# A change to a kernel

A Trainium2 kernel in raw Bass. Each change is traced through the code before it is run; then its result is given, and at the end why.

## The inputs

From the reference program:

~~~python
kernel_name = 'mk_macaron_d1_jaxref_r4_6a38c8'
~~~

The reference program's inputs, by name, type and shape:

~~~text
L0_attn_resid: float32 [2, 1024, 1024]
L0_attn_Wq: float32 [1024, 1024]
L0_attn_Wk: float32 [1024, 256]
L0_attn_Wv: float32 [1024, 256]
L0_attn_Wo: float32 [1024, 1024]
L0_ffn_gate_w: float32 [8, 1024]
L0_ffn_base_w: float32 [1024, 1024]
L0_ffn_base_b: float32 [1024]
L0_ffn_lora_A: float32 [8, 16, 1024]
L0_ffn_lora_B: float32 [8, 1024, 16]
~~~

## The kernel

This version passes the check below. Parts that the changes do not touch are left out, as marked.

~~~python
from contextlib import ExitStack
import numpy as np
import concourse.bass as bass
from concourse import mybir
F32 = mybir.dt.float32
F32R = mybir.dt.float32r
BF16 = mybir.dt.bfloat16
U32 = mybir.dt.uint32
ALU = mybir.AluOpType
ACT = mybir.ActivationFunctionType
P = 128
B, T, D = 2, 1024, 1024
N = B * T
KC = D // P
NT = N // P
# ... lines 16 to 21 left out
WIDE = D + ER + E
EPS = 1e-5
ROUTE = 10
NEG = -1.0e30
NQ = T // P
# ... lines 27 to 32 stand in the diff
def row_keys(i, c):
    return min(HALF, (i + 1) * P - c * HALF)
def row_maximum(dve, item, src, score_mask, row_max, part_max):
    _, i, g, c = item
    keys = row_keys(i, c)
# ... lines 38 to 42 left out
    return dve.tensor_tensor_reduce(out=src[:, 0:keys], in0=src[:, 0:keys], in1=mask, scale=1.0,
                                    scalar=part_max[:, g, own] if c else -3.0e38, op0=ALU.add, op1=ALU.max, accum_out=out)
def split_products(pe, out, stat_hi, stat_lo, mov_hi, mov_lo, start, stop):
    pe.matmul(out, stat_hi, mov_hi, start=start, stop=False)
    pe.matmul(out, stat_hi, mov_lo, start=False, stop=False)
    return pe.matmul(out, stat_lo, mov_hi, start=False, stop=stop)
# ... lines 49 to 54 stand in the diff
    return {"wt": pair("wt", [P, KC, WIDE]),
            "bt": pair("bt", [P, D])}
def flat(tile):
    return tile[:, :, :].rearrange("p c n -> p (c n)") if len(tile.shape) == 3 else tile[:, :]
# ... lines 59 to 64 stand in the diff
            return ctx.enter_context(nc.sbuf_tensor(f"{name}_{n}", shape, dt))
        def sem(n):
            return ctx.enter_context(nc.semaphore(f"{name}_{n}"))
        x_ring = sb("x_ring", [P, 4, D], F32)
        fw = ffn_weights(nc, ctx, name)
        (wt_hi, wt_lo), (bt_hi, bt_lo) = fw["wt"], fw["bt"]
        if prep:
            early = prep["early"]
            raw = flat(early)
# ... lines 74 to 77 left out
            wq_raw = sb("wq_raw", [P, 2, PIECE], F32)
            wq_hi, wq_lo = prep["wq"]
        if attn:
            wo_hi, wo_lo = attn["wo"]
# ... lines 82 to 87 stand in the diff
        mv = sb("mv", [P, 2], F32)
        std = sb("std", [P, 1], F32)
        rstd = sb("rstd", [P, 1], F32)
        eps = sb("eps", [P, 1], F32)
# ... lines 92 to 107 left out
        ps = attn["ps"] if attn else ctx.enter_context(nc.psum_tensor(f"{name}_ps", [P, 8, HALF], F32))
        hT_ps = ps[:, 0:2, :].rearrange("p a (c n) -> p (a c) n", n=P)
        PARTS = [slice(0, 400), slice(400, 800), slice(800, D)]
        def part_ps(part, par):
            return ps[:, 2 + part + (par if part == 2 else 0), 0:PARTS[part].stop - PARTS[part].start]
        def gl_ps(par, a, z):
            at = D - PARTS[2].start
            return ps[:, 4 + par, at + a:at + z]
# ... lines 116 to 118 left out
        last_lora_ps = ps[:, 1, 0:D - PARTS[2].start]
        pair_ps = [[ps[:, 2, 0:400], ps[:, 3, 0:400], ps[:, 4, 0:WIDE - 800]],
                   [ps[:, 6, 0:400], ps[:, 7, 0:400], ps[:, 5, 0:WIDE - 800]]]
        def added_ps(part, t, par):
            if prep and isinstance(t, int) and t == 1:
                return pair_ps[1][part] if part < 2 else ps[:, 2, 0:D - PARTS[2].start]
            return part_ps(part, par) if part < 2 else last_lora_ps
        def turned_low(t):
            return ps[:, 3, 0:P] if prep and isinstance(t, int) and t == 1 else lowT_ps
        def raw_view(c):
            if c == 3:
                return flat(x_ring[:, 2:4, :])[:, 0:WIDE]
# ... lines 131 to 134 left out
        if prep:
# ... lines 136 to 142 left out
        if attn:
# ... lines 144 to 148 left out
        passed = sem("passed")
        const_loaded = sem("const_loaded")
        if prep:
# ... lines 152 to 154 left out
        bias_loaded = sem("bias_loaded")
        w_hi_done = sem("w_hi_done")
        w_lo_done = sem("w_lo_done")
        ln_step = sem("ln_step")
# ... lines 159 to 164 stand in the diff
        route = sem("route")
        exp_done = sem("exp_done")
        low_ready = sem("low_ready")
        low_turned = sem("low_turned")
        lowT_hi_done = sem("lowT_hi_done")
        lowT_lo_done = sem("lowT_lo_done")
        ffn_done = sem("ffn_done")
        ffn_added = sem("ffn_added")
        last_added = sem("last_added")
        bias_ready = sem("bias_ready")
        bias_added = sem("bias_added")
        stored = [sem(f"stored{s}") for s in range(4)]
        def x_wait(eng, i, u):
# ... lines 178 to 183 stand in the diff
            eng.dma_start(half_bias[:], base_b.rearrange("(a n) -> a n", a=1).broadcast_to([P, D])).then_inc(bias_loaded, 16)
        def load_ctx(eng, t, par):
            eng.dma_start(ctxT[par][:, 1, :, :].bitcast(F32), attn["ctx"][bass.ds(t, 1), :, :, :].rearrange("t c p n -> p (t c) n")).then_inc(ctx_loaded[par], 16)
        def run_tiles(eng, step):
            for u in range(2 if prep else 0, 4):
                step(0, u, u, 3)
            with eng.Fori(1, NT // 4 - 1, 1) as i:
                for u in range(4):
                    step(i, 4 * i + u, u, 3)
            for u in range(4):
                step(NT // 4 - 1, NT - 4 + u, u, 3 - u)
        def early_tile(t):
            return t - (NT - 4) if prep and isinstance(t, int) and t >= NT - 4 else None
# ... lines 197 to 200 left out
        def _(sp):
            if attn:
                for loaded in ctx_loaded:
                    sp.sem_inc(loaded, 16)
            load_x(sp, 0, 0)
            if attn:
                load_ctx(sp, 2, 0)
                load_x(sp, 1, 1)
            if prep:
                for c in range(KC + 1):
# ... lines 211 to 216 left out
                    if c < KC:
                        sp.dma_start(raw_view(c), prep["ffn_w"][c, :, :]).then_inc(chunk_loaded[c], 16)
                    else:
                        sp.dma_start(raw_view(c)[:, 0:D], prep["ffn_bt"]).then_inc(chunk_loaded[c], 16)
# ... lines 221 to 223 left out
            if attn:
                for c in range(KC):
                    if c == 5:
                        load_x(sp, 2, 2)
                    sp.dma_start(wt_lo[:, c, :].bitcast(F32), attn["ffn_w"][c, :, :]).then_inc(chunk_loaded[c], 16)
                sp.dma_start(bt_lo[:].bitcast(F32), attn["ffn_bt"]).then_inc(chunk_loaded[KC], 16)
                load_bias(sp)
# ... lines 231 to 236 stand in the diff
                    load_ctx(sp, t + 3, (u + 1) % 2)
                if more >= 3:
                    s = (u + 3) % 4
                    sp.wait_ge(stored[s], (i + (u + 3) // 4) * 16 + (16 if s == 3 else 0))
# ... lines 241 to 246 stand in the diff
                    sp.dma_start(wq_raw[:, u % 2, :], prep["Wq"][bass.ds((2 * i + u // 2) * P, P), (u % 2) * PIECE:(u % 2 + 1) * PIECE]).then_inc(wq_loaded[u % 2], 16)
# ... lines 248 to 256 stand in the diff
            run_tiles(sp, step)
            for s in range(4):
                sp.wait_ge(stored[s], 16 * (NT // 4) + (16 if s == 3 and not prep else 0))
            if prep:
                sp.wait_ge(copy_stored, 16 * (1 + NT))
        @block.gpsimd
        def _(pool):
            pool.memset(eps[:], EPS).then_inc(eps_set, 1)
            pool.sem_inc(stored[3], 16)
            def add_bias(i, u):
                pool.wait_ge(h_ready, 4 * i + u + 1)
                pool.tensor_tensor(x_ring[:, u, :], x_ring[:, u, :], half_bias[:], ALU.add).then_inc(bias_added, 1)
            def low_wq(i, u):
                pool.wait_ge(wq_hi_done, 4 * i + (u + 1))
                pool.tensor_tensor(wq_piece(1, i, u), wq_raw[:, u % 2, :], wq_piece(0, i, u).bitcast(F32),
                                   ALU.subtract).then_inc(wq_lo_done, 1)
            if attn:
                pool.wait_ge(hT_lo_done, 2)
            pool.wait_ge(bias_loaded, 16)
            pool.tensor_scalar(half_bias[:], half_bias[:], 0.5, None, ALU.mult).then_inc(bias_ready, 1)
            pool.wait_ge(bias_ready, 1)
            if prep:
                pool.wait_ge(low_ready, 1)
            add_bias(0, 0)
            if prep:
                pool.wait_ge(low_ready, 2)
            add_bias(0, 1)
            for u in range(4):
                if u >= 2:
                    add_bias(0, u)
                if prep:
                    low_wq(0, u)
            with pool.Fori(1, NT // 4, 1) as i:
                for u in range(4):
                    add_bias(i, u)
                    if prep:
                        low_wq(i, u)
        @block.tensor
        def _(pe):
            pe.sem_inc(ffn_added, 3)
            pe.sem_inc(low_turned, 1)
            pe.sem_inc(lowT_lo_done, 1)
            pe.sem_inc(ffn_done, 1)
            if attn:
                pe.sem_inc(wo_done, 2)
            if prep:
# ... lines 303 to 306 left out
            def turn_h(t):
                pe.wait_ge(h_ready, t + 1)
                pe.wait_ge(hT_lo_done, t)
                if not isinstance(t, int) or t > 0:
                    pe.wait_ge(lowT_lo_done, t)
                    pe.wait_ge(ffn_added, 3 * t)
                for c in range(KC):
                    last = pe.transpose(hT_ps[:, c, :], h[:, c * P:(c + 1) * P], ident[:])
                last.then_inc(h_turned, 1)
            def base(t, par, part, landing=False):
                cols = slice(PARTS[part].start, WIDE if part == 2 else PARTS[part].stop)
                out = ps[:, 2 + part + (par if part == 2 else 0), 0:cols.stop - cols.start]
                if part < 2:
                    pe.wait_ge(ffn_added, 3 * t + part + 1)
                else:
                    pe.wait_ge(hT_lo_done, t + 1)
                    if not isinstance(t, int) or t > 0:
                        pe.wait_ge(ffn_added, 3 * t)
                for c in range(KC):
                    if landing:
                        pe.wait_ge(w_lo_done, c + 1)
                    last = split_products(pe, out, hT_hi[:, par, c, :], hT_lo[:, par, c, :],
# ... lines 329 to 331 left out
            def pair_chunk(t, c, parts):
                pe.wait_ge(hT_lo_done, t + 1)
                pe.wait_ge(w_lo_done, c + 1)
                for part in parts:
                    cols = slice(PARTS[part].start, WIDE if part == 2 else PARTS[part].stop)
                    last = split_products(pe, pair_ps[t][part], hT_hi[:, t, c, :], hT_lo[:, t, c, :],
                                          wt_hi[:, c, cols], wt_lo[:, c, cols], c == 0, part == 2 and c == KC - 1)
                    if part == 2 and c == KC - 1:
# ... lines 340 to 350 stand in the diff
                    out = added_ps(part, t, par)
                    split_products(pe, out, lowT_hi[:], lowT_lo[:], bt_hi[:, cols], bt_lo[:, cols],
                                   part == 2, True).then_inc(ffn_done, 1)
            def project(t, u, banks, added):
                par = u % 2
                pe.wait_ge(ctx_lo_done, t + 1)
                for half in range(2):
# ... lines 358 to 360 left out
                    for c in range(KC):
                        last = split_products(pe, banks[:, half, :], ctxT[par][:, 0, c, :], ctxT[par][:, 1, c, :],
                                              wo_hi[:, c, cols], wo_lo[:, c, cols], c == 0, c == KC - 1)
                    last.then_inc(wo_done, 1)
            if attn:
                project(1, 1, wo_ps, None)
                turn_h(0)
                project(2, 2, first_ps, 2 + 1)
            else:
                turn_h(0)
            if prep:
# ... lines 372 to 374 left out
                turn_h(1)
# ... lines 376 to 388 left out
                turn_low(0, True)
# ... lines 390 to 396 left out
                pe.wait_ge(ffn_added, 6)
                turn_low(1, False)
                turn_h(2)
                lora(1, 1)
                base(2, 0, 2)
            else:
# ... lines 403 to 412 stand in the diff
                lora(t, u % 2)
                if more >= 1:
                    base(t + 1, (u + 1) % 2, 2)
            run_tiles(pe, step)
            if prep:
                for _ in range(WARM):
                    pe.transpose(hT_ps[:, 0, :], ident[:], ident[:])
        @block.scalar
        def _(act):
            def high_weight(c):
                act.wait_ge(chunk_loaded[c], 16)
                if c < KC:
                    act.activation(wt_hi[:, c, :], raw_view(c), ACT.Copy, scale=0.5).then_inc(w_hi_done, 1)
                else:
                    act.activation(bt_hi[:], raw_view(c)[:, 0:D], ACT.Copy, scale=2.0).then_inc(w_hi_done, 1)
# ... lines 428 to 430 left out
            def high_lowT(t):
                act.wait_ge(low_turned, t + 2)
                act.activation(lowT_hi[:], turned_low(t), ACT.Copy).then_inc(lowT_hi_done, 1)
            def high_wq(i, u):
# ... lines 435 to 442 stand in the diff
            if prep:
                act.dma_start(ident[:], consts["identity"]).then_inc(ident_loaded, 16)
            act.wait_ge(eps_set, 1)
            def high_landed(c):
                act.wait_ge(chunk_loaded[c], 32)
                if c < KC:
                    act.activation(wt_hi[:, c, :], wt_lo[:, c, :].bitcast(F32), ACT.Copy, scale=0.5).then_inc(w_hi_done, 1)
                else:
                    act.activation(bt_hi[:], bt_lo[:].bitcast(F32), ACT.Copy, scale=2.0).then_inc(w_hi_done, 1)
            def high_ctx(i, t, u):
                act.wait_ge(ctx_loaded[u % 2], (2 * i + u // 2) * 16 + 16)
                act.activation(ctxT[u % 2][:, 0, :, :], ctxT[u % 2][:, 1, :, :].bitcast(F32), ACT.Copy).then_inc(ctx_hi_done, 1)
            if prep:
                act.activation(spare[:], eps[:], ACT.Sqrt)
            deviation(0)
            if prep:
# ... lines 459 to 462 left out
                deviation(1)
# ... lines 464 to 468 left out
                deviation(2)
                gap_exp(0)
                high_lowT(0)
                deviation(3)
                gap_exp(1)
                high_lowT(1)
# ... lines 475 to 477 left out
            else:
# ... lines 479 to 482 left out
                high_landed(2)
                high_landed(3)
                deviation(1)
                for c in range(4, KC + 1):
# ... lines 487 to 497 stand in the diff
                if early_tile(t) is not None:
                    act.wait_ge(early_step, 4 * u + 3)
                    act.activation(early_std[:], early_mv[:, 1:2], ACT.Sqrt, bias=eps[:, 0:1]).then_inc(early_std_ready, 1)
                if prep:
# ... lines 502 to 504 left out
        def _(dve):
            def low_weight(c):
                dve.wait_ge(w_hi_done, c + 1)
                if c < KC:
                    dve.scalar_tensor_tensor(wt_lo[:, c, :], raw_view(c), 0.5, wt_hi[:, c, :].bitcast(F32),
                                             ALU.mult, ALU.subtract).then_inc(w_lo_done, 1)
                else:
                    dve.scalar_tensor_tensor(bt_lo[:], raw_view(c)[:, 0:D], 2.0, bt_hi[:].bitcast(F32),
                                             ALU.mult, ALU.subtract).then_inc(w_lo_done, 1)
            def moments(i, t, u):
                x = x_ring[:, u % 4, :]
                if attn is None:
                    x_wait(dve, i, u)
                else:
                    dve.wait_ge(wo_added, 2 * t + 4)
                for half in range(2):
                    dve.bn_stats(stats[:, half, :], x[:, half * HALF:(half + 1) * HALF]).then_inc(ln_step, 1)
                wait_apart(dve, ln_step, 4 * t + 2, passed)
                dve.bn_aggr(mv[:], stats[:, :, :].rearrange("p a b -> p (a b)")).then_inc(ln_step, 1)
            def normalize(t, u):
# ... lines 525 to 535 stand in the diff
                wait_apart(dve, gl_done, t + 1, passed)
                dve.max(top[:], logits).then_inc(route, 1)
                wait_apart(dve, route, ROUTE * t + 1, passed)
                dve.max_index(top_idx[:], top[:], logits).then_inc(route, 1)
                dve.tensor_tensor(gap[:], top[:, 1:2], top[:, 0:1], ALU.subtract).then_inc(route, 1)
# ... lines 541 to 547 left out
                dve.tensor_tensor(w2[:], expgap[:], w1[:], ALU.mult).then_inc(route, 1)
                dve.tensor_scalar(wf1[:], expert[:], idx_f[:, 0:1], w1[:, 0:1], ALU.is_equal, ALU.mult).then_inc(route, 1)
                dve.wait_ge(route, ROUTE * t + 8)
                dve.tensor_scalar(wf2[:], expert[:], idx_f[:, 1:2], w2[:, 0:1], ALU.is_equal, ALU.mult).then_inc(route, 1)
# ... lines 552 to 555 left out
                dve.tensor_tensor(low_s[:].rearrange("p (e r) -> p e r", r=R),
                                  gl_ps(par, 0, ER).rearrange("p (e r) -> p e r", r=R),
                                  w_full[:].broadcast_to([P, E, R]), ALU.mult).then_inc(low_ready, 1)
            def add_projection(i, t, u, banks=wo_ps):
                x_wait(dve, i, u)
                for half in range(2):
                    cols = slice(half * HALF, (half + 1) * HALF)
                    dve.wait_ge(wo_done, 2 * t + half + 1)
                    dve.tensor_tensor(x_ring[:, u % 4, cols], banks[:, half, :], x_ring[:, u % 4, cols],
                                      ALU.add).then_inc(wo_added, 1)
            def early_norm(j):
                tile = early[:, j, :]
# ... lines 568 to 570 left out
                wait_apart(dve, early_step, 4 * j + 2, passed)
# ... lines 572 to 575 left out
                dve.tensor_scalar(tile, tile, early_mv[:, 0:1], early_rstd[:, 0:1], ALU.subtract, ALU.mult)
            def layer_norm(i, t, u):
                moments(i, t, u)
                normalize(t, u)
            def low_landed(c):
                dve.wait_ge(w_hi_done, c + 1)
                lo, hi, scale = (wt_lo[:, c, :], wt_hi[:, c, :], 0.5) if c < KC else (bt_lo[:], bt_hi[:], 2.0)
                dve.scalar_tensor_tensor(lo, lo.bitcast(F32), scale, hi.bitcast(F32), ALU.mult, ALU.subtract).then_inc(w_lo_done, 1)
            def low_ctx(t, u):
                dve.wait_ge(ctx_hi_done, t - 1)
                hi, lo = ctxT[u % 2][:, 0, :, :].bitcast(F32), ctxT[u % 2][:, 1, :, :]
                dve.tensor_tensor(lo, lo.bitcast(F32), hi, ALU.subtract).then_inc(ctx_lo_done, 1)
            if attn:
# ... lines 589 to 591 left out
            def low_lowT(t):
                dve.wait_ge(lowT_hi_done, t + 1)
                dve.tensor_tensor(lowT_lo[:], turned_low(t), lowT_hi[:].bitcast(F32), ALU.subtract).then_inc(lowT_lo_done, 1)
            def add_ffn(t, u):
                dve.wait_ge(bias_added, t + 1)
                dve.wait_ge(gl_done, t + 1)
                dve.tensor_tensor(x_ring[:, u, PARTS[2]], part_ps(2, u % 2), x_ring[:, u, PARTS[2]],
                                  ALU.add).then_inc(last_added, 1)
                for part, cols in enumerate(PARTS):
                    dve.wait_ge(ffn_done, 3 * t + (part + 2))
                    if part == 2:
                        dve.wait_ge(last_added, t + 1)
                    dve.tensor_tensor(x_ring[:, u, cols], added_ps(part, t, u % 2), x_ring[:, u, cols],
                                      ALU.add).then_inc(ffn_added, 1)
            layer_norm(0, 0, 0)
            if prep:
# ... lines 608 to 618 left out
                layer_norm(0, 2, 2)
                dve.wait_ge(const_loaded, CONSTS)
                routing(0, 0)
                moments(0, 3, 3)
                low_lowT(0)
                routing(1, 1)
                add_ffn(0, 0)
# ... lines 626 to 631 stand in the diff
                low_ctx(2, 2)
                low_landed(1)
                low_hT(0, 0)
                add_projection(0, 1, 1)
# ... lines 636 to 641 stand in the diff
                low_landed(KC)
# ... lines 643 to 658 stand in the diff
def qkv_stage(nc, x_src, wq, early, heads, v_out, w, consts, ident, scr, x_stored, v_stored):
    NCH = T // HALF
    TC = HALF // P
    KV = NKV * DH
    WRAW = 2
    ROW_FROM, ROW_SLOTS, PER_O = 2, 4, 6
    NO = KC + KV // P
    with ExitStack() as ctx:
        def sb(n, shape, dt):
            return ctx.enter_context(nc.sbuf_tensor(f"qkv_{n}", shape, dt))
        def sem(n):
            return ctx.enter_context(nc.semaphore(f"qkv_{n}"))
        wq_hi, wq_lo = wq
        hT = sb("hT", [P, 2, KC, HALF], F32R)
        hT_hi, hT_lo = [[heads[:, part, :, :], hT[:, part, :, :]] for part in range(2)]
# ... lines 674 to 676 left out
        x_ring = early[:, 0:2, :]
        h = early[:, 2, :]
        stats = sb("stats", [P, 2, 6], F32)
        mv = sb("mv", [P, 2], F32)
        std = sb("std", [P, 1], F32)
        rstd = sb("rstd", [P, 1], F32)
# ... lines 683 to 689 left out
        q_stacks = [hT_hi[0], flat(wq_lo)[:, KC * HALF:].rearrange("p (b n) -> p b n", n=HALF)]
        behind = hT_lo[0].rearrange("p c n -> p (c n)")
# ... lines 692 to 697 left out
        ps = ctx.enter_context(nc.psum_tensor("qkv_ps", [P, 8, HALF], F32))
# ... lines 699 to 701 left out
        passed = sem("passed")
# ... lines 703 to 707 left out
        ln_step = sem("ln_step")
        std_ready = sem("std_ready")
        h_ready = sem("h_ready")
        h_turned = sem("h_turned")
        hT_hi_done = sem("hT_hi_done")
# ... lines 713 to 747 left out
        def _(sp):
            def load_x(t, slot):
                sp.wait_ge(h_ready, t + 1)
                sp.dma_start(x_ring[:, slot, :], x_src[bass.ds(t * P, P), :]).then_inc(x_loaded[slot], 16)
            for loaded in x_loaded:
                sp.sem_inc(loaded, 16 * TC // 2)
            def load_queries(n, loaded):
                for row, part in enumerate(("q_hi", "q_hi", "q_lo")):
                    dst = q_stacks[n][row * DH:(row + 1) * DH, :, :]
                    sp.dma_start(dst.bitcast(F32), scr[part][n].rearrange("h (g d) t -> d (h g) t", d=DH)).then_inc(loaded, 16)
            def load_keys(n, loaded):
                for row, part in enumerate(("k_hi", "k_lo", "k_hi")):
                    sp.dma_start(k_stacks[n][row * DH:(row + 1) * DH, :].bitcast(F32), scr[part][n]).then_inc(loaded, 16)
            def load_negative(half):
                sp.wait_ge(row_read, number[(TURN_A, TURN_B)[half]] + (ROW_SLOTS + 1))
                for row, src in enumerate((neg_hi, neg_lo)):
                    dst = q_stacks[0][KROWS + row:KROWS + row + 1, half * G:(half + 1) * G, :].rearrange("p g t -> p (g t)")
                    sp.dma_start(dst.bitcast(F32), src).then_inc(neg_loaded, 16)
# ... lines 766 to 768 left out
            for j in range(KC):
                if j == WRAW:
                    sp.wait_ge(h_turned, TC + 1)
# ... lines 772 to 777 left out
                for cols, src in ((slice(0, KV), w["Wk"]), (slice(KV, 2 * KV), w["Wv"])):
                    sp.dma_start(wkv_raw[:, j % WRAW, cols], src[j * P:(j + 1) * P, :]).then_inc(wkv_loaded[j % WRAW], 16)
# ... lines 780 to 796 left out
        def _(pe):
            pe.sem_inc(h_turned, 1)
            pe.sem_inc(v_done, 1)
            def turn_h(b, t, first_tiles=False):
                tile = b * (NCH * TC) + t
                if not first_tiles:
                    pe.wait_ge(h_ready, tile + 3)
                    pe.wait_ge(hT_lo_done, tile + 1)
                hT_ps = turned_ps[t if first_tiles else 0]
                rows = early[:, t, :] if first_tiles else h
                for c in range(KC):
                    last = pe.transpose(hT_ps[:, c, :], rows[:, c * P:(c + 1) * P], ident[:])
                last.then_inc(h_turned, 1)
# ... lines 810 to 876 left out
        def _(act):
            def deviation(b, t):
                act.wait_ge(ln_step, b * (4 * NCH * TC) + (4 * t + 4))
                act.activation(std[:], mv[:, 1:2], ACT.Sqrt, bias=eps[:, 0:1]).then_inc(std_ready, 1)
            def high_hT(b, t, early=False):
                tile = b * (NCH * TC) + t
                act.wait_ge(h_turned, tile + 2)
                act.activation(hT_hi[(t // TC) % NCH][:, :, (t % TC) * P:(t % TC + 1) * P],
                               turned_ps[t if early else 0], ACT.Copy).then_inc(hT_hi_done, 1)
            def high_out(b, g):
                act.wait_ge(rope_done, b * (NCH * NO) + (g + 3))
                act.wait_ge(out_stored[g % 2], b * (NCH * NO * 16) + (g // 2) * 32 + 16)
                act.activation(rope_hi[:, g % 2, :], rope[:, g % 2, :], ACT.Copy).then_inc(hi_done, 1)
# ... lines 890 to 910 left out
            def high_weight(j):
                act.wait_ge(wkv_loaded[j % WRAW], 32 * (j // WRAW + 1))
                act.activation(wkv_hi[:, j, :], wkv_raw[:, j % WRAW, :], ACT.Copy).then_inc(wkv_hi_done, 1)
            def negative(half):
# ... lines 915 to 918 left out
                act.activation(neg_hi.bitcast(F32R), slot_ps[q % ROW_SLOTS][0:G * QH, 0:P], ACT.Copy, scale=-1.0).then_inc(neg_hi_done, 1)
            def step(b, ch, more):
# ... lines 921 to 937 left out
                for s in range(TC):
# ... lines 939 to 941 left out
                    act.activation(v_out[:, t % 2, :], ps[:, 6 + t % 2, 0:KV], ACT.Copy).then_inc(v_copied, 1)
# ... lines 943 to 953 left out
        def _(pool):
            pool.memset(eps[:], EPS).then_inc(eps_set, 1)
            pool.sem_inc(lo_done, 2)
            def low_weight(j):
                pool.wait_ge(wkv_hi_done, j + 1)
                pool.tensor_tensor(wkv_lo[:, j, :], wkv_raw[:, j % WRAW, :], wkv_hi[:, j, :].bitcast(F32),
                                   ALU.subtract).then_inc(wkv_lo_done, 1)
            pool.wait_ge(const_loaded, CONSTS)
            def low_part(b, g):
                pool.wait_ge(hi_done, b * (NCH * NO) + (g + 1))
                pool.tensor_tensor(rope_lo[:, g % 2, :], rope[:, g % 2, :], rope_hi[:, g % 2, :].bitcast(F32),
                                   ALU.subtract).then_inc(lo_done, 1)
            def chunk_step(b, g):
# ... lines 967 to 970 left out
                    pool.tensor_tensor(rot[:, g % 2, :], rot[:, g % 2, :], sin[:, cols], ALU.mult).then_inc(sin_done, 1)
# ... lines 972 to 987 left out
        def _(dve):
            def moments(b, t):
                dve.wait_ge(x_loaded[t % 2], b * (NCH * TC * 8) + 16 * (t // 2 + 1))
                dve.wait_ge(ln_step, 4 * (b * (NCH * TC) + t) + 1)
                for half in range(2):
                    dve.bn_stats(stats[:, half, :], x_ring[:, t % 2, half * HALF:(half + 1) * HALF]).then_inc(ln_step, 1)
                dve.wait_ge(h_ready, b * (NCH * TC) + (t + 2))
                wait_apart(dve, ln_step, 4 * (b * (NCH * TC) + t) + 3, passed)
                dve.bn_aggr(mv[:], stats[:, :, :].rearrange("p a b -> p (a b)")).then_inc(ln_step, 1)
            def normalize(b, t):
                tile = b * (NCH * TC) + t
                dve.wait_ge(std_ready, tile + 1)
                dve.reciprocal(rstd[:], std[:]).then_inc(ln_step, 1)
                dve.wait_ge(ln_step, 4 * tile + 5)
                dve.wait_ge(h_turned, tile + 1)
                dve.tensor_scalar(h, x_ring[:, t % 2, :], mv[:, 0:1], rstd[:, 0:1], ALU.subtract, ALU.mult).then_inc(h_ready, 1)
            def low_hT(b, t, early=False):
                hT_ps = turned_ps[t if early else 0]
                hi, lo = [hT[(t // TC) % NCH][:, :, (t % TC) * P:(t % TC + 1) * P] for hT in (hT_hi, hT_lo)]
                dve.wait_ge(hT_hi_done, b * (NCH * TC) + (t + 1))
                dve.tensor_tensor(lo, hT_ps, hi.bitcast(F32), ALU.subtract).then_inc(hT_lo_done, 1)
# ... lines 1009 to 1012 left out
            def row_item(it):
                q = number[it]
                src = slot_ps[q % ROW_SLOTS]
# ... lines 1016 to 1018 left out
                if it[0] == "turn":
                    dve.wait_ge(neg_hi_done, it[1] + 1)
                    dve.scalar_tensor_tensor(neg_lo.bitcast(F32R), src[0:G * QH, 0:P], -1.0,
                                             neg_hi, ALU.mult, ALU.subtract).then_inc(row_read, 1)
# ... lines 1023 to 1025 left out
                wait_apart(dve, row_filled, q + 1, passed)
                row_maximum(dve, it, src, score_mask, row_max, part_max).then_inc(row_read, 1)
            dve.sem_inc(row_read, ROW_SLOTS)
            dve.sem_inc(hT_lo_done, 1)
            dve.sem_inc(ln_step, 4 * TC + 1)
            dve.sem_inc(h_ready, 2 + TC)
# ... lines 1032 to 1037 left out
            def step(b, ch, more):
                cols = slice(ch * HALF, (ch + 1) * HALF)
                for o in range(NO):
# ... lines 1041 to 1046 left out
                    wait_apart(dve, rope_done, b * (NCH * NO) + (g + 1), passed)
                    dve.stream_shuffle(rot[:, g % 2, :], bank, swap).then_inc(swapped, 1)
                    dve.wait_ge(lo_done, b * (NCH * NO) + (g + 1))
                    dve.tensor_tensor(rope[:, g % 2, :], bank, cos[:, cols], ALU.mult).then_inc(cos_done, 1)
# ... lines 1051 to 1061 left out
def attention_stage(nc, consts, ident, scr, wo, wo_src, heads, shared, ps, v_stored):
# ... lines 1063 to 1074 left out
    with ExitStack() as ctx:
        def sb(n, shape, dt):
            return ctx.enter_context(nc.sbuf_tensor(f"at_{n}", shape, dt))
        def sem(n):
            return ctx.enter_context(nc.semaphore(f"at_{n}"))
# ... lines 1080 to 1105 left out
        passed = sem("passed")
# ... lines 1107 to 1138 left out
        def blocks(u):
# ... lines 1140 to 1195 left out
        def load_q(eng, n, heads, loaded):
            for row, part in enumerate((0, 0, 1)):
                dst = q_stack(n)[row * DH:(row + 1) * DH, :, :, :].rearrange("p h g t -> p (h g) t")
                eng.dma_start(dst[:, heads, :].bitcast(F32), q_src[part][n][:, heads, :]).then_inc(loaded, 16)
        def load_k(eng, n, keys, loaded):
            for row, part in enumerate(("k_hi", "k_lo", "k_hi")):
                eng.dma_start(ks[row * DH:(row + 1) * DH, n % RING, keys].bitcast(F32), scr[part][n][:, keys]).then_inc(loaded, 16)
        @block.sync
        def _(sp):
# ... lines 1205 to 1211 left out
            def load_rows(n, half):
                sp.wait_ge(slot_read, number[n, (TURN_A, TURN_B)[half]] + (SLOTS + 1))
                for row, src in enumerate((neg_hi, neg_lo)):
                    dst = q_stack(n)[KROWS + row:KROWS + row + 1, half, :, :].rearrange("p g t -> p (g t)")
                    sp.dma_start(dst.bitcast(F32), src[:, half, :].bitcast(F32)).then_inc(rows_loaded[half], 16)
# ... lines 1217 to 1226 left out
            for stored in v_stored:
                sp.wait_ge(stored, NT * 8 + 16)
# ... lines 1229 to 1254 left out
        def _(pool):
# ... lines 1256 to 1260 left out
            def mask(n, u):
                count = len(units[u][1])
                tile = probs[:, (NU * n + u) % PROBS, :, :].rearrange("p g (b n) -> p g b n", b=2)[:, :, 0:count, 0:P]
                wait_apart(pool, exp_done, NU * G * n + (G * (u + 1) + BANKS), passed)
                pool.affine_select(out=tile, in_=tile, compare_op=ALU.is_ge, fill=0.0, base=0,
                                   pattern=[[0, G], [0, count], [1, P]], channel_multiplier=-1).then_inc(mask_done, 1)
            def divide(n, half):
                pool.wait_ge(recip_done, 2 * n + (half + 2))
                pool.wait_ge(ctx_copied, 2 * n + (half + 2))
                pool.tensor_tensor(ctxn[:, half, :], ctxn[:, half, :], recip[:], ALU.mult).then_inc(mult_done, 1)
# ... lines 1271 to 1288 left out
            def low_wo(n):
                pool.wait_ge(wo_hi_done, n + 1)
                pool.tensor_tensor(wo_piece(1, n), wo_raw[:], wo_piece(0, n).bitcast(F32),
                                   ALU.subtract).then_inc(wo_lo_done, 1)
# ... lines 1293 to 1314 left out
        def _(pe):
            for loaded in rows_loaded:
                pe.sem_inc(loaded, ROW_LOADS + 16)
# ... lines 1318 to 1404 left out
        def _(act):
            def negative(n, half):
# ... lines 1407 to 1409 left out
                act.activation(neg_hi[:, half, :], slot_ps[q % SLOTS][0:G * QH, 0:P], ACT.Copy, scale=-1.0).then_inc(neg_hi_done, 1)
# ... lines 1411 to 1425 left out
            def copy_chunk(n, half):
                act.wait_ge(unit_done, NU * n + (NU + LAST_OF[half] + 1))
                act.wait_ge(ctx_stored[half], 16 * n + 16)
                act.activation(ctxn[:, half, :], ctx_ps, ACT.Copy).then_inc(ctx_copied, 1)
# ... lines 1430 to 1516 left out
def build(nc, ins, consts, out):
# ... lines 1518 to 1527 left out
    copy = {k: nc.dram_tensor(f"copy_{k}", shape, F32).ap() for k, shape in (("wt", (KC, P, WIDE)), ("bt", (P, D)))}
# ... lines 1529 to 1531 left out
    wide = [whole.enter_context(nc.sbuf_tensor(f"wide_{part}", [P, KC, D], F32R)) for part in ("hi", "lo")]
# ... lines 1533 to 1535 left out
    with ExitStack() as ctx:
        early = ctx.enter_context(nc.sbuf_tensor("early", [P, 4, D], F32))
        ffn_stage(nc, "f1", x, x1, base_b, consts, ident, chunk_loaded, prep={"wq": wide, "early": early, "Wq": ins["L0_attn_Wq"], "copy": copy, **raw},
                  x_stored=x_stored)
        heads = over.enter_context(nc.sbuf_tensor("heads", [P, 2, KC, HALF], F32R, side="right"))
        v_out = over.enter_context(nc.sbuf_tensor("v_out", [P, 2, NKV * DH], F32, side="right"))
        qkv_stage(nc, x1, wide, early, heads, v_out, attn_w, consts, ident, scr, x_stored, v_stored)
    with ExitStack() as ctx:
        shared = ctx.enter_context(nc.sbuf_tensor("shared", [P, 2, 2, KC, P], F32R))
        ps = ctx.enter_context(nc.psum_tensor("ps", [P, 8, HALF], F32))
        attention_stage(nc, consts, ident, scr, wide, ins["wo_rows"], heads, shared, ps, v_stored)
        over.close()
        ffn_stage(nc, "f2", x1, y, base_b, consts, ident, chunk_loaded,
                  attn={"wo": wide, "ctxT": shared, "ps": ps, "ffn_w": copy["wt"], "ffn_bt": copy["bt"],
# ... lines 1550 to 1589 left out
~~~

## The check

Each version is built for the chip and then run in the instruction-level simulator with its race detector on. The run must end, and the outputs must be finite and agree with the reference within bounds. A version can fail by a data race, a semaphore race, a deadlock, NaN or inf, wrong values, a read of memory that it has not written, or a refusal by the build. The simulator fills memory that was never written with NaN and refuses most reads of bytes that still belong to an earlier tile. The race detector takes semaphore waits and drains, with what follows from them, as order. Queue order serves between TensorE's matmuls and transposes, except in the row-tile case below; on another engine it does not order a compute instruction's write after an earlier compute instruction's read, whatever the distance. It also counts as data races, when nothing orders them, two engines on one PSUM bank and 32-partition quadrant, reads included; two matmuls from different row tiles of one tiling mode into one bank and quadrant; and two Pool instructions in which different Q7 cores both read or both write the same 16 partitions, the cores being counted from each operand's start partition. A wait on an engine's compute instruction covers its earlier compute instructions. Most reads of SBUF or PSUM bytes last written under another tensor's name are refused, padding included.

## Change 1, to the kernel above

~~~diff
--- before.py
+++ after.py
@@ -27,6 +27,8 @@
 QH = NQ // 2
 KROWS = 3 * DH
 MASK = HALF + P
+SQ = 32
+EXCHANGED = (P // SQ) ** 2 * 16
 ROWS = [("row", i, g, c) for i in (*reversed(range(QH)), *range(QH, NQ)) for c in range(i // QH + 1) for g in range(G)]
 TURN_A, TURN_B = ("turn", 0), ("turn", 1)
 TURN_AT = QH * G + G
@@ -49,6 +51,11 @@
 def wait_apart(eng, sem, value, passed):
     eng.wait_ge(sem, value)
     eng.sem_inc(passed, 1)
+def exchange(sp, blocks, landing, loaded):
+    for a in range(P // SQ):
+        for b in range(P // SQ):
+            src = blocks[a * SQ:(a + 1) * SQ, :].rearrange("i (c b j) -> i c b j", b=P // SQ, j=SQ)[:, :, b, :]
+            sp.dma_start(landing[b * SQ:(b + 1) * SQ, :, a * SQ:(a + 1) * SQ].bitcast(F32), src).then_inc(loaded, 16)
 def ffn_weights(nc, ctx, name):
     def pair(n, shape):
         return [ctx.enter_context(nc.sbuf_tensor(f"{name}_{n}_{part}", shape, F32R)) for part in ("hi", "lo")]
@@ -59,6 +66,7 @@
 def ffn_stage(nc, name, x_src, x_dst, base_b, consts, ident, chunk_loaded, prep=None, attn=None, x_stored=None):
     RAW = 3
     WARM = 16
+    FROM = 3 if prep else 1
     PIECE = KC * D // NT
     with ExitStack() as ctx:
         def sb(n, shape, dt):
@@ -82,6 +90,7 @@
             ctxT = [attn["ctxT"][:, par, :, :, :] for par in range(2)]
         half_bias = sb("half_bias", [P, D], F32)
         h = sb("h", [P, D], F32)
+        blocks = prep["early"][:, 3, :] if prep else sb("blocks", [P, D], F32)[:]
         hT_hi = sb("hT_hi", [P, 2, KC, P], F32R)
         hT_lo = sb("hT_lo", [P, 2, KC, P], F32R)
         stats = sb("stats", [P, 2, 6], F32)
@@ -159,6 +168,8 @@
         std_ready = sem("std_ready")
         h_ready = sem("h_ready")
         h_turned = sem("h_turned")
+        in_blocks = sem("in_blocks")
+        hT_landed = sem("hT_landed")
         hT_hi_done = sem("hT_hi_done")
         hT_lo_done = sem("hT_lo_done")
         gl_done = sem("gl_done")
@@ -178,6 +189,8 @@
             eng.wait_ge(x_loaded[u % 4], (i + u // 4) * 16 + 16)
         def first_tile(t):
             return isinstance(t, int) and t == 0
+        def by_tensor(t):
+            return isinstance(t, int) and t < FROM
         def load_x(eng, t, s):
             eng.dma_start(x_ring[:, s, :], x_src[bass.ds(t * P, P), :]).then_inc(x_loaded[s], 16)
         def load_bias(eng):
@@ -231,6 +244,13 @@
                 sp.dma_start(expert[:], consts["expert"]).then_inc(const_loaded, 16)
             if prep:
                 sp.dma_start(prep["copy"]["bt"], prep["ffn_bt"]).then_inc(copy_stored, 16)
+            def turn(t, par):
+                sp.wait_ge(in_blocks, t - FROM + 1)
+                if not (isinstance(t, int) and t < 2):
+                    sp.wait_ge(ffn_done, 3 * t - 4)
+                exchange(sp, blocks, hT_lo[:, par, :, :], hT_landed)
+            if attn:
+                turn(1, 1)
             def step(i, t, u, more):
                 if attn and more >= 3:
                     sp.wait_ge(wo_done, 2 * t + 4)
@@ -241,6 +261,8 @@
                     load_x(sp, t + 3, s)
                 if early_tile(t) is not None:
                     sp.wait_ge(stored[u], 16 + (16 if u == 3 else 0))
+                    if u == 3:
+                        sp.wait_ge(hT_landed, (NT - FROM) * EXCHANGED)
                     sp.dma_start(early[:, u, :], x_dst[u * P:(u + 1) * P, :]).then_inc(early_loaded, 16)
                 if prep:
                     sp.wait_ge(wq_lo_done, 4 * i + (u + 1))
@@ -248,9 +270,13 @@
                     half = slice((u % 2) * P // 2, (u % 2 + 1) * P // 2)
                     sp.dma_start(prep["copy"]["wt"][bass.ds(2 * i + u // 2, 1), half, :].rearrange("c p n -> (c p) n"),
                                  prep["ffn_w"][bass.ds(2 * i + u // 2, 1), half, :].rearrange("c p n -> (c p) n")).then_inc(copy_stored, 16)
+                if prep and more >= 2 and not by_tensor(t + 2):
+                    turn(t + 2, u % 2)
                 sp.wait_ge(ffn_added, 3 * t + 6)
                 own = x_stored if prep and isinstance(t, int) and t == NT - 1 else stored[u]
                 sp.dma_start(x_dst[bass.ds(t * P, P), :], x_ring[:, u, :]).then_inc(own, 16)
+                if attn and more >= 2:
+                    turn(t + 2, u % 2)
             if prep:
                 for u in range(2):
                     step(0, u, u, 3)
@@ -340,11 +366,14 @@
                         last.then_inc(gl_done, 1)
             def turn_low(t, more):
                 pe.wait_ge(low_ready, t + 1)
+                pe.wait_ge(lowT_lo_done, t + 1)
                 if more:
                     pe.wait_ge(hT_lo_done, t + 2)
                 pe.transpose(turned_low(t), low_s[:], ident[:]).then_inc(low_turned, 1)
             def lora(t, par):
                 pe.wait_ge(lowT_lo_done, t + 2)
+                if not (isinstance(t, int) and t < 2):
+                    pe.wait_ge(ffn_added, 3 * t + 3)
                 if attn and first_tile(t):
                     pe.wait_ge(w_lo_done, KC + 1)
                 for part, cols in enumerate(PARTS):
@@ -403,10 +432,8 @@
                 base(0, 0, 2, True)
                 pe.wait_ge(wo_added, 2 + 6)
             def step(i, t, u, more):
-                if more >= 1:
-                    turn_h(t + 1)
                 base(t, u % 2, 0)
-                turn_low(t, more >= 1)
+                turn_low(t, False)
                 if attn and more >= 2 and not first_tile(t):
                     project(t + 2, u + 2, wo_ps, 2 * t + 5)
                 base(t, u % 2, 1)
@@ -435,8 +462,12 @@
                 act.wait_ge(wq_loaded[u % 2], (2 * i + u // 2) * 16 + 16)
                 act.activation(wq_piece(0, i, u), wq_raw[:, u % 2, :], ACT.Copy).then_inc(wq_hi_done, 1)
             def high_hT(t, par):
-                act.wait_ge(h_turned, t + 1)
-                act.activation(hT_hi[:, par, :, :], hT_ps, ACT.Copy).then_inc(hT_hi_done, 1)
+                if by_tensor(t):
+                    act.wait_ge(h_turned, t + 1)
+                else:
+                    act.wait_ge(hT_landed, (t - FROM + 1) * EXCHANGED)
+                src = hT_ps if by_tensor(t) else hT_lo[:, par, :, :].bitcast(F32)
+                act.activation(hT_hi[:, par, :, :], src, ACT.Copy).then_inc(hT_hi_done, 1)
             def deviation(t):
                 act.wait_ge(ln_step, 4 * t + 3)
                 act.activation(std[:], mv[:, 1:2], ACT.Sqrt, bias=eps[:, 0:1]).then_inc(std_ready, 1)
@@ -487,11 +518,13 @@
                     high_landed(c)
             def step(i, t, u, more):
                 gap_exp(t)
+                if prep and more >= 2:
+                    deviation(t + 2)
                 act.wait_ge(ffn_done, 3 * t + 1)
+                high_lowT(t)
                 if more >= 1:
                     high_hT(t + 1, (u + 1) % 2)
-                high_lowT(t)
-                if more >= 2:
+                if attn and more >= 2:
                     deviation(t + 2)
                 if attn and more >= 3:
                     high_ctx(i, t + 3, u + 3)
@@ -525,11 +558,18 @@
                 dve.wait_ge(std_ready, t + 1)
                 dve.reciprocal(rstd[:], std[:]).then_inc(ln_step, 1)
                 dve.wait_ge(ln_step, 4 * t + 4)
-                dve.wait_ge(h_turned, t)
+                if by_tensor(t) or by_tensor(t - 1):
+                    dve.wait_ge(h_turned, t)
                 dve.tensor_scalar(h[:], x_ring[:, u % 4, :], mv[:, 0:1], rstd[:, 0:1], ALU.subtract, ALU.mult).then_inc(h_ready, 1)
+            def to_blocks(t):
+                if not by_tensor(t - 1):
+                    dve.wait_ge(hT_landed, (t - FROM) * EXCHANGED)
+                wait_apart(dve, h_ready, t + 1, passed)
+                dve.transpose(blocks, h[:]).then_inc(in_blocks, 1)
             def low_hT(t, par):
                 dve.wait_ge(hT_hi_done, t + 1)
-                dve.tensor_tensor(hT_lo[:, par, :, :], hT_ps, hT_hi[:, par, :, :].bitcast(F32),
+                src = hT_ps if by_tensor(t) else hT_lo[:, par, :, :].bitcast(F32)
+                dve.tensor_tensor(hT_lo[:, par, :, :], src, hT_hi[:, par, :, :].bitcast(F32),
                                   ALU.subtract).then_inc(hT_lo_done, 1)
             def routing(t, par):
                 logits = gl_ps(par, ER, ER + E)
@@ -626,6 +666,7 @@
                 low_lowT(1)
                 low_hT(2, 0)
                 normalize(3, 3)
+                to_blocks(3)
                 add_ffn(1, 1)
             else:
                 low_landed(0)
@@ -636,6 +677,7 @@
                 low_landed(2)
                 low_landed(3)
                 layer_norm(0, 1, 1)
+                to_blocks(1)
                 for c in range(4, KC):
                     low_landed(c)
                 add_projection(0, 2, 2, first_ps)
@@ -643,16 +685,22 @@
                 dve.wait_ge(const_loaded, CONSTS)
             def step(i, t, u, more):
                 routing(t, u % 2)
+                if prep and more >= 2:
+                    layer_norm(i, t + 2, u + 2)
+                low_lowT(t)
+                if prep and more >= 2:
+                    to_blocks(t + 2)
                 if more >= 1:
                     low_hT(t + 1, (u + 1) % 2)
-                low_lowT(t)
-                if more >= 2:
-                    if attn and not first_tile(t):
+                if attn and more >= 2:
+                    if not first_tile(t):
                         add_projection(i, t + 2, u + 2)
                     layer_norm(i, t + 2, u + 2)
                 if early_tile(t) is not None:
                     early_norm(u)
                 add_ffn(t, u)
+                if attn and more >= 2:
+                    to_blocks(t + 2)
                 if attn and more >= 3:
                     low_ctx(t + 3, u + 3)
             run_tiles(dve, step)
~~~

### Trace

1. Hunks in order.
 - Constants `SQ = 32` and `EXCHANGED = 16 * 16 = 256`.
 - `exchange`: 16 DMAs from `blocks` into one parity of `hT_lo`.
 - `FROM` is 3 with `prep`, 1 with `attn`. `blocks` is `early[:, 3, :]` in f1 and a new 4 KiB tensor in f2.
 - Semaphores `in_blocks`, `hT_landed`; helper `by_tensor`.
 - SP: `turn(t, par)`, before the store in f1 and after it in f2; an extra wait before the load of `early[:, 3, :]`.
 - PE: `turn_h(t + 1)` leaves the step; `turn_low` and `lora` gain waits.
 - ACT: `high_hT` reads `hT_lo`; `deviation` and `high_lowT` move.
 - DVE: `h_turned` wait becomes conditional; `to_blocks`; `low_hT` works in place; step order changes.

2. Is the index algebra right? The Trainium skill (VectorE page) says DVE transposes independent 32x32 blocks. So `blocks[32a+i, 128c+32b+j] = h[32a+j, 128c+32b+i]`. The DMA puts this at `landing[32b+i, c, 32a+j]`. The wanted value is `h[32a+j, 128c+32b+i]`. They match. Both sides have shape [32, 8, 32], and the last dimension is contiguous. Partitions come from dim 0 only. `.bitcast(F32)` makes the dtypes equal, so no cast is needed on the SP queue.

3. Does f2 have room for 4 KiB more? WIDE is partly hidden, so the comparison is with f1. f1 holds `early` 16384 B, `wq_raw` 2*512*4 = 4096 B, and `wide`, the weights, `x_ring`, `half_bias`, `h` and the hT pairs. f2 holds `shared` 2*2*8*128*4 = 16384 B, `blocks` 4096 B and the same rest. `over.close()` comes before f2. The large tensors total the same as in f1, which fits and does not grow. Only small hidden tensors could differ.

4. Count the exchanges. f1: `step(0,1,1,3)` gives `turn(3, 1)`; t = 2, 3 give 4, 5; the loop has i = 1, 2, so t = 4..11 gives 6..13; t = 12, 13 give 14, 15. That is 13 exchanges, equal to `NT - FROM`. f2: `turn(1, 1)` and then t = 0..13 give 2..15, or 15 exchanges. Parity `u % 2` equals `(t + 2) % 2`.

5. Can two exchanges share a count on `hT_landed`? `turn(t+1)` needs `in_blocks` from `to_blocks(t+1)`, which first waits for `(t + 1 - FROM) * 256`. In f1 `to_blocks(4)` waits for 256 and `to_blocks(5)` for 512. In f2 `to_blocks(2)` waits for 256. Exchange t has wholly landed before exchange t+1 is issued, so every threshold is met by one set of increments. The same wait keeps `blocks` from being overwritten while it is read.

6. May DMA overwrite `hT_lo[par]`? `ffn_done` starts at 1 and tile k part 0 brings 3k+2. For tile t the threshold 3t-4 is tile t-2 part 0. `lora(t-2)` follows every base matmul of t-2 on the PE queue, so both `hT_hi[par]` and `hT_lo[par]` are free. t = 3 in f1 needs 5, which is `lora(1)` after the `pair_chunk` reads. t = 2 in f2 needs 2. t = 1 in f2 writes parity 1 before any printed use of it. ACT writes `hT_hi` behind `hT_landed`, so it inherits this order. DVE rewrites `hT_lo` behind `hT_hi_done`, after the ACT read.

7. Is `h` overwritten too early? `normalize(3)` in f1 has `by_tensor(2)` true and waits for `h_turned` 3; `normalize(1)` in f2 waits for 1. Later tiles have only the DVE transpose as reader. `normalize(t)` waits for `ln_step` 4t+4, its own reciprocal, issued after `to_blocks(t-1)`. A wait on that instruction covers the earlier transpose. `to_blocks` waits for `h_ready` t+1 before its read.

8. `early[:, 3, :]` in f1: raw weight chunks used this area. `to_blocks(3)` follows `add_ffn(0, 0)`, which needs `lora(0)` and therefore all weights split. The wait on `h_ready` 4 covers the earlier DVE reads; ACT reads lie behind `w_hi_done`. At the other end, t = 15 loads slot 3 only after `hT_landed` 13*256 = 3328. The last turn was issued at t = 13, so this cannot hang. Slots 0 to 2 are not touched. Whether the hidden lines after `raw = flat(early)` place anything else there is not printed.

9. The removed `turn_h(t + 1)` carried `ffn_added` 3t+3, `hT_lo_done` and `lowT_lo_done` waits. `lora(t)` part 2 starts bank 1 anew, which DVE reads in `add_ffn(t-1)`. For t >= 2 the wait is put back. What of f2, t = 1, where it is skipped? `lora(1)` waits for `lowT_lo_done` 3. With one initial increment, that is `low_lowT(1)`, in DVE step 1 after all of `add_ffn(0)`. The DVE wait covers the reads, so bank 1 is free. f1 at t = 1 uses bank 2 and had `ffn_added` 6 just before.

10. `turn_low(t)` loses its `hT_lo_done` t+2 wait. `low_ready` t+1 is the end of `routing(t)`, after `add_ffn(t-1)`, and `lowT_lo_done` t+1 is `low_lowT(t-1)`. The last PE transpose of h is read by `low_hT(2)` in f1, and `base(2, 0, 2)` already waits for 3; in f2 `base(0, ...)` waits for 1. Whichever of banks 0 and 1 `lowT_ps` has, these reads are over. `base(t+1, ..., 2)` keeps its own `hT_lo_done` t+2 and `ffn_added` 3t+3.

11. Does f1 deadlock, middle trip t = 6? DVE: routing(6), LN(8), `low_lowT(6)`, `to_blocks(8)`, `low_hT(7)`, `add_ffn(6)`. ACT: gap_exp(6), deviation(8), `ffn_done` 19, `high_lowT(6)`, `high_hT(7)`. LN(8) needs the load SP issued at step 5. `to_blocks(8)` and `high_hT(7)` need exchange 7 from SP step 5, which needs `to_blocks(7)` in DVE step 5 and `lora(5)` part 0. `lora(5)` needs `low_lowT(5)`, before `to_blocks(7)` in DVE step 5. SP step 6 needs `to_blocks(8)` and `lora(6)`, neither of which needs SP step 6's turn. No cycle. First trip: SP step 1 wants `in_blocks` 1 and `ffn_done` 5, and PE reaches `lora(1)` without it.

12. f2, start: SP waits in `turn(1, 1)` with x tiles 0 to 2, ctx 2, weights, bias and constants already issued. `to_blocks(1)` needs only these. Pool's `hT_lo_done` 2 comes from `low_hT(1)` in DVE step 0, before `add_ffn(0)` wants the bias. Middle t = 6: `low_hT(7)` needs exchange 7, issued in SP step 5 after store 5; `add_ffn(5)` and `to_blocks(7)` are in DVE step 5. `project(8)` needs `low_ctx(8)`, also DVE step 5, and its load, issued at the start of SP step 5. Last: t = 14 uses exchange 15 from SP step 13. No cycle.

13. Small buffers. `lowT_hi` is rewritten only after `ffn_done` 3t+1, still ahead of `high_lowT`. `low_s` is rewritten after `low_lowT(t)`, which lies behind `low_turned`. `mv` is rewritten behind the bn_stats wait; `std` behind `ln_step` 4t+3; `rstd` behind `std_ready`. The WARM transposes touch bank 0 after `lora(15)`.

14. Weighing: no fault was found in data, counts, banks or cycles. The riskiest new access is the DMA write into `hT_lo[par]` beside PE reads, closed by `sp.wait_ge(ffn_done, 3 * t - 4)`; next is bank 1 in `lora(1)` of f2, closed by `pe.wait_ge(lowT_lo_done, t + 2)`. What remains is the hidden small tensors and the hidden use of `early`. The forecast is a pass.

Verdict before the run: it passes the check (chance of passing: 82 in 100).

### Result

The version failed with a data race.

~~~text
PsumBankConflict: PSUM bank conflict (core 0): PE WRITE(f1_ps) and the earlier DVE READ(f1_ps) both use PSUM bank 2, partitions 0-31, and nothing orders them: the earlier instruction is DVE instruction #65 and engine PE is only synchronized with DVE instructions through #63.
Prior Instruction I-2236 : DVE TensorTensor wait:S[f1_last_added]>=2 out=[dt.float32@f1_x_ring_set+1824:[[4096, 128], [1, 224]]] in=[dt.float32@f1_ps_set+1024:[[4096, 128], [1, 224]], dt.float32@f1_x_ring_set+1824:[[4096, 128], [1, 224]]] op=AluOpType.add  update:S[f1_ffn_added]++1
Current Instruction I-877 :  PE Matmult wait:S[f1_ffn_added]>=7 out=[dt.float32@f1_ps_set+1024:[[4096, 128], [1, 400]]] in=[dt.float32r@f1_wt_hi_set:[[9280, 128], [1, 400]], dt.float32r@f1_hT_hi_set:[[2048, 128], [1, 128]]] start_tensor_calc=True stop_tensor_calc=False tile_size=(128, 128) tile_position=(0, 0) 
~~~

## Trying a fix

The PE matmul (I-877) writes columns 0 to 400 of bank 2 behind `ffn_added` 7. The earlier DVE add (I-2236) reads 224 columns of that bank and is #65; PE knows DVE only through #63. In f1, `added_ps(2, 1, par)` returns `ps[:, 2, 0:D - PARTS[2].start]`. After the initial 3, `add_ffn(0)` reaches 6 and `add_ffn(1)` reaches 7, 8, 9, so the bank 2 read brings 9. `base(2, 0, 0)` waits for `3 * t + part + 1`, which is 7. Removing `turn_h(t + 1)` from the PE step removed its wait for 9 at t = 2. A repair can supply 9 before this matmul; `base` is where the bank is reused. Tile 1 alone has this layout; bank 3, with `turned_low(1)`, is already covered by `lora(1)`.

~~~diff
--- before.py
+++ after.py
@@ -344,5 +344,5 @@
                 out = ps[:, 2 + part + (par if part == 2 else 0), 0:cols.stop - cols.start]
                 if part < 2:
-                    pe.wait_ge(ffn_added, 3 * t + part + 1)
+                    pe.wait_ge(ffn_added, 3 * t + (3 if prep and isinstance(t, int) and t == 2 else part + 1))
                 else:
                     pe.wait_ge(hT_lo_done, t + 1)
~~~

At t = 2 in f1 both `base` parts now wait for 9, the end of `add_ffn(1)`, so the bank 2 read is over. That add needs `lora(1)`, already issued on PE, and `to_blocks(3)`, which needs no later matmul, so no cycle arises. Later tiles and f2 keep their counts. The remaining risk is a second fault behind this one, in hidden bank placements, in the in-place `low_hT`, or in f2, which this run had not reached. Chance of passing: 84 in 100.

The patched version stopped with an error in the simulator.

~~~text
RuntimeError: Attempt to update semaphore #152 f2_stored3 but uncleared and last updated by f1_stored1
~~~

### A second try, on top of the first

The first fault is gone; another that it hid now shows. `pool.sem_inc(stored[3], 16)` opens f2, and semaphore #152 of `f2_stored3` was last used by `f1_stored1`, uncleared. `ExitStack` releases the `stored` semaphores of f1 in the order 3, 2, 1, 0. Three semaphores of f2 likely found no unused number, and `f2_stored3`, its last, took the third released. `in_blocks` and `hT_landed` add two per `ffn_stage` call, four in all. A repair must save as many. `last_added` is needless: the wait for part 1 of `add_ffn`, `ffn_added` 3t + 5 (initial 3, two adds), covers the earlier DVE add. `bias_ready` can be the second Pool increment of `eps_set`, where waits for 1 keep their meaning. Both have only printed uses, as far as shown.

~~~diff
--- before.py
+++ after.py
@@ -182,6 +182,4 @@
         ffn_done = sem("ffn_done")
         ffn_added = sem("ffn_added")
-        last_added = sem("last_added")
-        bias_ready = sem("bias_ready")
         bias_added = sem("bias_added")
         stored = [sem(f"stored{s}") for s in range(4)]
@@ -300,6 +298,6 @@
                 pool.wait_ge(hT_lo_done, 2)
             pool.wait_ge(bias_loaded, 16)
-            pool.tensor_scalar(half_bias[:], half_bias[:], 0.5, None, ALU.mult).then_inc(bias_ready, 1)
-            pool.wait_ge(bias_ready, 1)
+            pool.tensor_scalar(half_bias[:], half_bias[:], 0.5, None, ALU.mult).then_inc(eps_set, 1)
+            pool.wait_ge(eps_set, 2)
             if prep:
                 pool.wait_ge(low_ready, 1)
@@ -637,9 +635,9 @@
                 dve.wait_ge(gl_done, t + 1)
                 dve.tensor_tensor(x_ring[:, u, PARTS[2]], part_ps(2, u % 2), x_ring[:, u, PARTS[2]],
-                                  ALU.add).then_inc(last_added, 1)
+                                  ALU.add)
                 for part, cols in enumerate(PARTS):
                     dve.wait_ge(ffn_done, 3 * t + (part + 2))
                     if part == 2:
-                        dve.wait_ge(last_added, t + 1)
+                        dve.wait_ge(ffn_added, 3 * t + 5)
                     dve.tensor_tensor(x_ring[:, u, cols], added_ps(part, t, u % 2), x_ring[:, u, cols],
                                       ALU.add).then_inc(ffn_added, 1)
~~~

Each `ffn_stage` call again takes as many semaphores as before the change, so f2 should find unused numbers as the original did. The part 2 add waits only for DVE instructions already issued, and Pool for its own memset and multiply, so neither can deadlock. A left-out use of a removed name would stop the build. The exchange in f2 has not been simulated yet and is the larger remaining risk. Chance of passing: 80 in 100.

The patched version passed the check.

The run confirms both repairs together; the patched version was not run on a chip. The PE wait restores the order that the change removed, and the semaphore edits were not tested alone. The count of three and the order in which released numbers are handed out were inferred; no printed line gives the number of free semaphores. By that count a saving of three would do, so "A repair must save as many" is stricter than the try's own reasoning. The part 2 add does not wait only for DVE instructions: `pe.sem_inc(ffn_added, 3)` supplies 3 of the count. That add now also waits for the part 1 add, which its data do not need.

## Why change 1 failed

The Trainium skill's PSUM page says that two engines must not use one bank and quadrant at once. Before the change, `turn_h(t + 1)` stood ahead of `base` in the PE step and carried the order; the new wait in `lora` comes too late. The matmul also starts a new group over a LoRA result that may not yet be taken, so a chip could give wrong values too (not run). A semaphore must also be clear before another name updates it.

The trace in hindsight. Step 9 went wrong. It listed the waits lost with `turn_h(t + 1)`, but tested `ffn_added` 3t+3 only for the next `lora`. Its remark that f1 at t = 1 uses bank 2 clears the write by `lora(1, 1)`. The next writer of that bank, `base(2, 0, 0)`, was not tried against the read of that result.

Step 10 checked `ffn_added` for `base` part 2 only, and `turn_low(2)` comes after the part 0 matmuls. Step 14's "no fault was found in data, counts, banks or cycles" therefore fails, and the access that it names as riskiest is not in either message.

The trace also checked the space for the new tensor but not the supply of semaphores. Step 1 lists `in_blocks` and `hT_landed`, and no step asks whether two more in each `ffn_stage` call still find unused numbers. The patched version takes as many as the kernel before the change.

To carry over. When a call is removed from an engine's queue, test each wait it made against every later instruction on that queue, above all where a special-case tile uses a different PSUM bank from the rest. Count new semaphores as carefully as new bytes.
